# A change to a kernel

A Trainium2 kernel in raw Bass. Each change is traced through the code before it is run; then its result is given, and at the end why.

## The inputs

The reference program's inputs, by name, type and shape:

~~~text
x: float32 [8, 64, 1024]
ctx_2048: float32 [8, 1601, 1024]
mask_BxSx4224_bf0: bool [8, 64, 2112]
L0_xattn_wq: float32 [1024, 1024]
L0_xattn_wk: float32 [1024, 1024]
L0_xattn_wv: float32 [1024, 1024]
L0_xattn_wo: float32 [1024, 1024]
L0_attn_w_qkv: float32 [3072, 1024]
L0_attn_w_out: float32 [1024, 1024]
L0_ffn_Wg: float32 [8, 1024, 1024]
L0_ffn_Wu: float32 [8, 1024, 1024]
L0_ffn_Wd: float32 [8, 1024, 1024]
L0_ffn_Wr: float32 [1024, 8]
L0_ffn_temperature: float32 [1]
~~~

## The kernel

This version passes the check below. Parts that the changes do not touch are left out, as marked.

~~~python
import concourse.bass as bass
from concourse import mybir
from contextlib import ExitStack
F32 = mybir.dt.float32
F32R = mybir.dt.float32r
BF16 = mybir.dt.bfloat16
I32 = mybir.dt.int32
ALU = mybir.AluOpType
ACT = mybir.ActivationFunctionType
AX = mybir.AxisListType
P = 128
B, QL, D, KV = 8, 64, 1024, 1601
C = D // P
# ... lines 14 to 17 left out
HALF = 512
UNIT = 2048
RING = 4
AHEAD = RING - 1
MORE_RAW = 2
KFULL = 3 * HALF
KREM = KV - KFULL
KTAIL = KREM + 1
# ... lines 26 to 28 left out
FULL, KEY_LAST, VALUE_LAST, BLOCK = "full", "key_last", "value_last", "block"
def attention_units():
    blocks = iter(range(C))
    def stretch(what, b, extra):
        for u in range(7):
            yield what, b, u
            if u == (4 if what == "keys" else 2) and extra:
                yield "block", None, next(blocks)
    units = list(stretch("keys", 0, True))
    for s in range(B):
        if s + 1 < B:
            units += stretch("keys", s + 1, s < 6)
        units += stretch("values", s, s == 0)
    assert next(blocks, None) is None
    return units
ATTENTION = attention_units()
U_Q, U_K = 0, 4
U_KEYS0 = 8
U_WO = U_KEYS0 + len(ATTENTION)
LATE = 6
HALVES = {("keys", 7, 3): 0, ("keys", 7, 5): 1, ("values", 6, 0): 2, ("values", 6, 2): 3, ("values", 6, 6): 4,
          ("values", 7, 1): 5}
U_QKV = U_WO + 4
# ... lines 52 to 55 left out
W_FFN = U_FFN - U_WO + W_WO
# ... lines 57 to 77 left out
def released():
    silent, table = 0, []
    def unit(sem, value):
        nonlocal silent
        if sem is None:
# ... lines 83 to 95 left out
    for what, b, u in ATTENTION:
        if what == "block":
            unit("block_ready", u + 1)
        elif what == "keys":
# ... lines 100 to 113 left out
def landing_slots():
    slots, counts, before, used, last = [], [], [], {}, {}
    for k in range(U_FFN + NE * PER_EXPERT):
        if U_KEYS0 <= k < U_WO:
            slot = (k - U_KEYS0) % (RING + MORE_RAW)
        else:
            slot = k % RING
        before.append(last.get(slot, -1))
        last[slot] = k
# ... lines 123 to 126 left out
class Steps:
    def __init__(self, engine, sem):
        self.engine, self.sem, self.n, self.k, self.i, self.per = engine, sem, 0, 0, 0, 0
# ... lines 130 to 132 left out
    def wait(self):
        self.engine.wait_ge(self.sem, self.n + self.k + self.per * self.i)
    def loop(self, i, per):
        self.n, self.k, self.i, self.per = self.n + self.k, 0, i, per
    def end(self, turns):
        assert self.k == self.per, (self.k, self.per)
        self.n, self.k, self.i, self.per = self.n + self.per * turns, 0, 0, 0
def perceiver_block(nc, x_d, ctx_d, keys_d, tail_d, w_d, wr_d, temp_d, ident_d, rope_d, route_d, count_d, out_d):
    with ExitStack() as ctx:
        def sb(name, shape, dt=F32):
            return ctx.enter_context(nc.sbuf_tensor(name, shape, dt))
        def sem(name):
            return ctx.enter_context(nc.semaphore(name))
        new_k_d = nc.dram_tensor("new_keys_t", (B, P, C * QL), F32).ap()
        x_mid_d = nc.dram_tensor("x_mid", (P, TT * D), F32).ap()
        x_norm_d = nc.dram_tensor("x_norm", (TOK, D), F32).ap()
        ps = ctx.enter_context(nc.psum_tensor("ps", [P, 8, HALF], F32))
        raw = sb("raw", [P, RING, UNIT])
        hi = sb("hi", [P, RING, UNIT], F32R)
        lo = sb("lo", [P, RING, UNIT], F32R)
        xq = sb("xq", [P, (B + 1) * C * QL])
        act_hi = sb("act_hi", [P, C, TOK], F32R)
        act_lo = sb("act_lo", [P, C, TOK], F32R)
        ident = sb("ident", [P, P])
        ident = ident[:, :]
        wr_hi = sb("wr_hi", [P, C, NE], F32R)
        wr_lo = sb("wr_lo", [P, C, NE], F32R)
        eps = sb("eps", [P, 1])
        stats = sb("stats", [P, TT, 2, 6])
        mv = sb("mv", [P, TT, 2])
        std = sb("std", [P, TT])
        rstd = sb("rstd", [P, TT])
        small = sb("small", [P, 15, TT * NE])
        item_w = sb("item_w", [P, TT, ITEMS])
        item_slot = sb("item_slot", [P, TT, ITEMS])
        meta = sb("meta", [P, 1 + MORE], I32)
        x = xq[:, 0:TT * D].rearrange("p (t d) -> p t d", t=TT)
        q = xq[:, :].rearrange("p (b c n) -> p b c n", b=B + 1, c=C)
        x_loaded = [sem(f"x_loaded{t}") for t in range(TT)]
        x_reloaded = sem("x_reloaded")
        x_mid_stored = sem("x_mid_stored")
        x_mid_loaded = [sem(f"x_mid_loaded{t}") for t in range(TT)]
        ident_loaded = sem("ident_loaded")
        router_loaded = sem("router_loaded")
        temp_loaded = sem("temp_loaded")
        landed = [sem(f"landed{s}") for s in range(RING + MORE_RAW)]
        new_landed = sem("new_landed")
        block_ready = sem("block_ready")
        block_copied = sem("block_copied")
        block_turned = sem("block_turned")
        new_v_copied = sem("new_v_copied")
        scaled_ready = sem("scaled_ready")
        new_p_ready = sem("new_p_ready")
        new_p_copied = sem("new_p_copied")
        early_copied = sem("early_copied")
        late_p_cleared = sem("late_p_cleared")
        late_ready = sem("late_ready")
        late_hi = sem("late_hi")
# ... lines 191 to 196 stand in the diff
        dve_step = sem("dve_step")
        eps_set = sem("eps_set")
        stats_ready = sem("stats_ready")
        std_ready = sem("std_ready")
        xn_ready = sem("xn_ready")
        ln_hi = sem("ln_hi")
        ln_turned = sem("ln_turned")
        ln_lo = sem("ln_lo")
        v_copied = sem("v_copied")
        kv_stored = [sem(f"kv_stored{s}") for s in range(2)]
        q_hi_done = sem("q_hi_done")
        q_split = sem("q_split")
        s_ready = sem("s_ready")
        lorow_ready = sem("lorow_ready")
        s_evac = sem("s_evac")
        negmax_ready = sem("negmax_ready")
        p_ready = sem("p_ready")
        pt_ready = sem("pt_ready")
        pt_hi_done = sem("pt_hi_done")
        pt_split = sem("pt_split")
        o_ready = sem("o_ready")
        rinv_ready = sem("rinv_ready")
        twice_built = sem("twice_built")
        o_norm = sem("o_norm")
        ot_ready = sem("ot_ready")
        ot_hi_done = sem("ot_hi_done")
        ot_split = sem("ot_split")
        tq_ready = sem("tq_ready")
        tq_evac = sem("tq_evac")
        hs_ready = sem("hs_ready")
        hs_used = sem("hs_used")
        hs_shifted = sem("hs_shifted")
        hs_exp = sem("hs_exp")
        hp_ready = sem("hp_ready")
        hpt_ready = sem("hpt_ready")
        hpt_evac = sem("hpt_evac")
        ho_ready = sem("ho_ready")
        ho_hi = sem("ho_hi")
        ho_split = sem("ho_split")
        wr_hi_done = sem("wr_hi_done")
        wr_split = sem("wr_split")
        logits_ready = sem("logits_ready")
# ... lines 239 to 273 left out
        with ExitStack() as phase:
# ... lines 275 to 279 left out
            new_v = pb("new_v", [P, TT, D])
# ... lines 281 to 294 left out
        with ExitStack() as phase:
            qk = pb("qk", [P, TT, 2 * D])
            sc = pb("head_scores", [P, 2, D])
# ... lines 298 to 305 left out
        with ExitStack() as phase:
            with ExitStack() as early:
                def eb(name, shape, dt=F32):
                    return early.enter_context(nc.sbuf_tensor(name, shape, dt))
                rows = eb("rows", [P, NT, D])
                y = eb("y", [P, NT, D])
                sel = eb("sel", [P, TT, CAP], BF16)
                token_w = eb("token_w", [P, TT, ITEMS, LIST], BF16)
                item_list = eb("item_list", [P, TT, LIST], BF16)
                listed = eb("listed", [P, NT, LIST])
                slot_token = eb("slot_token", [P, NT])
                slot_w = eb("slot_w", [P, NT])
                source = eb("source", [P, NT], I32)
                target = eb("target", [P, 2, NT], I32)
                target_w = eb("target_w", [P, NT])
                count_b = eb("count_b", [P, 3, P], BF16)
                member_b = eb("member_b", [P, TT * NE], BF16)
            pb("qk_space", [P, TT, 2 * D])
            h_hi = pb("h_hi", [P, C, H_COLS], F32R)
            h_lo = pb("h_lo", [P, C, H_COLS], F32R)
            pb("front_end", [P, 4 * D - 2 * C * H_COLS])
            count_c = pb("count_c", [P, 2 * P])
            earlier, ones = count_c[:, 0:P], count_c[:, P:2 * P]
            earlier_b, later_b, ones_b = (count_b[:, j, :] for j in range(3))
            route_c = pb("route_c", [P, ROUTE])
            places = route_c[:, 0:CAP]
            expert_ids = route_c[:, CAP:CAP + NE]
            earlier_expert = route_c[:, CAP + NE:CAP + NE + NE * NE]
            token_id, token_p, token_t = (route_c[:, CAP + NE + NE * NE + j * TT:CAP + NE + NE * NE + (j + 1) * TT]
                                          for j in range(3))
        gate_up = xq[:, 0:4 * CAP].rearrange("p (s j n) -> p s j n", s=2, j=2)
        spare = xq[:, TT * D:TT * D + 2 * TT * NE * NE].rearrange("p (s n) -> p s n", s=2)
        logits_t = xq[0:NE, TT * D:TT * D + TOK]
        xg = act_hi
        def xn_rows(n, t):
            if n == 2 and t >= 2:
                return qkt[:, :, :].rearrange("p (s c) n -> p s (c n)", s=2)[:, t - 2, :]
            return xn1[:, t, :] if n == 0 else xn2[:, t % 2, :]
        v = x
        free = released()
        release = {"gu_ready": gu_ready, "y_ready": y_ready, "out_ready": out_ready, "unit_used": unit_used,
                   "s_ready": s_ready, "o_ready": o_ready, "block_ready": block_ready}
        assert len(free) == U_FFN + NE * PER_EXPERT
        slots, counts, before = landing_slots()
        def raw_of(k):
            slot = slots[k] if k < len(slots) else k % RING
            return raw[:, slot, :] if slot < RING else raw_more[:, slot - RING, :]
        def landing(k):
            if k < len(slots):
# ... lines 355 to 367 stand in the diff
                    load(k, keys_d[b, u])
                    return
                whole = raw_of(k)[:, 0:C * (KTAIL + QL)]
                load(k, tail_d[b].rearrange("p c n -> p (c n)"), dst=whole[:, 0:C * KTAIL])
                if b == 0:
                    for j in range(2):
                        sp.wait_ge(kv_stored[j], 16 * 4)
                sp.dma_start(whole[:, C * KTAIL:], new_k_d[b]).then_inc(new_landed, 16)
            def load_values(k, b, u):
                if u < 6:
                    load(k, ctx_d[b, 2 * P * u:2 * P * (u + 1), :].rearrange("(p j) d -> p j d", j=2),
                         dst=raw_of(k).rearrange("p (j d) -> p j d", j=2))
                else:
                    load(k, ctx_d[b, KFULL:KV, :], dst=raw_of(k)[0:KREM, 0:D])
            def load_block(k, f):
                load(k, w_d[W_V + f // 2, :, (f % 2) * D:(f % 2 + 1) * D], dst=raw_of(k)[:, 0:D])
            for t in range(TT):
                sp.dma_start(x[:, t, :], x_d[t * P:(t + 1) * P, :]).then_inc(x_loaded[t], 16)
                if t == 0:
                    sp.dma_start(ident, ident_d).then_inc(ident_loaded, 16)
                if t == 1:
                    load(0, w_d[0])
            for k in range(1, RING):
                load(k, w_d[k])
            sp.dma_start(wr_raw[:, :, :], wr_d).then_inc(router_loaded, 16)
            sp.dma_start(temp, temp_d).then_inc(temp_loaded, 16)
            for k in range(RING, U_KEYS0):
                load(k, w_d[k])
            for n, (what, b, u) in enumerate(ATTENTION):
                if what == "keys":
                    load_keys(U_KEYS0 + n, b, u)
                elif what == "values":
                    load_values(U_KEYS0 + n, b, u)
                else:
                    load_block(U_KEYS0 + n, u)
            for k in range(RING):
                load(U_WO + k, w_d[W_WO + k])
            with sp.Fori(0, (U_FFN + NE * PER_EXPERT - U_WO) // RING - 1) as i:
                for k in range(RING):
                    load(U_WO + RING + k, w_d[4 * i + (W_WO + RING + k)], RING, i)
            sp.wait_ge(meta_ready, 1)
            more = sp.value_load(meta[0:1, 0:1], min_val=0, max_val=MORE)
            with sp.If(more > 0):
                with sp.Fori(0, more) as j:
                    e = sp.value_load(meta[0:1, bass.ds(j + 1, 1)], min_val=0, max_val=NE - 1)
                    for k in range(PER_EXPERT):
                        load(U_FFN + NE * PER_EXPERT + k, w_d[PER_EXPERT * e + (W_FFN + k)], PER_EXPERT, j)
            sp.wait_ge(scattered, 64 * NE + 16)
        @block.gpsimd
        def _(pool):
            for f in range(C):
# ... lines 419 to 424 stand in the diff
            pool.wait_ge(ot_split, B - LATE)
            pool.dma_start(rope_c[:, :], rope_d).then_inc(rope_loaded, 16)
            pool.wait_ge(xn_ready, 2 * TT)
            pool.dma_start(x_mid_d, xq[:, 0:TT * D]).then_inc(x_mid_stored, 16)
            pool.wait_ge(x_mid_stored, 16)
            for t in range(TT):
                pool.wait_ge(ho_ready, t + 1)
                pool.dma_start(x[:, t, :], x_mid_d[:, t * D:(t + 1) * D]).then_inc(x_mid_loaded[t], 16)
            pool.wait_ge(ho_split, TT)
            pool.dma_start(route_c[:, :], route_d).then_inc(route_loaded, 16)
            pool.dma_start(count_c[:, :], count_d).then_inc(count_loaded, 16)
            for t in range(TT):
                pool.wait_ge(xn_ready, 2 * TT + t + 1)
                pool.dma_start(x_norm_d[t * P:(t + 1) * P, :], xn_rows(2, t)).then_inc(x_norm_stored, 16)
            pool.dma_start(out_d.rearrange("(t p) d -> p t d", p=P), x[:, :, :]).then_inc(scattered, 16)
            def gather(e):
                pool.wait_ge(list_ready, e + 1)
                pool.sem_inc(pool_passed, 1)
                pool.wait_ge(x_norm_stored, 16 * TT)
                for n in range(NT):
                    pool.indirect_dma_start(rows[0:R, n, :], None, x_norm_d,
                                            bass.IndirectOffsetOnAxis(ap=source[0:R, n:n + 1], axis=0))\
                        .then_inc(gathered[n], 16)
            def scatter(e, parts=((0, 0), (0, 1), (1, 0), (1, 1))):
                for g, n in parts:
                    pool.wait_ge(y_done, 4 * e + (2 * g + n + 2))
                    pool.sem_inc(pool_passed, 1)
                    pool.wait_ge(scattered, 16)
                    pool.indirect_dma_start(out_d.rearrange("t (g d) -> (t g) d", g=2),
                                            bass.IndirectOffsetOnAxis(ap=target[0:R, g, n:n + 1], axis=0),
                                            y[0:R, n, g * HALF:(g + 1) * HALF], None, compute_op=ALU.add)\
                        .then_inc(scattered, 16)
            gather(0)
            for e in range(NE):
                if e + 1 < NE:
                    gather(e + 1)
                    scatter(e)
            scatter(NE - 1, ((0, 0), (0, 1), (1, 0)))
            pool.wait_ge(meta_ready, 1)
            more = pool.value_load(meta[0:1, 0:1], min_val=0, max_val=MORE)
            scatter(NE - 1, ((1, 1),))
            with pool.If(more > 0):
                with pool.Fori(0, more) as j:
                    gather(j + NE)
                    scatter(j + NE)
                    pool.wait_ge(scattered, 64 * j + (64 * (NE + 1) + 16))
        TURN_BANK = 2
        LIST_BANK = 5
        SUM_AT = (NCH - 8) * QL + 8
        FIRST_BANK = 7
        Y_BANK = (0, 2)
        GU_BANK = (0, 6)
        LN_BANK = 4
        LOGITS_BANK = 3
        LOGITS_T_BANK = 2
        TQ_BANK, S_BANK, HO_BANK = 2, 6, 4
        P_BANK = (6, 6, 2, 6)
        TAIL_AT = (NCH - 1 - 8) * QL
        BLOCK_BANK, LATE_BANK, NEW_V_BANK, NEW_P_BANK = 3, 3, 4, 5
        def scores_at(j, rows):
# ... lines 485 to 517 stand in the diff
                kind = kind_of(k)
                at, value = landing(k)
                act.wait_ge(at, 16 * (per // RING) * i + value)
                if kind == KEY_LAST:
                    act.wait_ge(new_landed, 16 * (ATTENTION[k - U_KEYS0][1] + 1))
                if used:
                    act.wait_ge(*used)
                elif k >= RING:
                    name, value = free[k - RING + per]
                    grows = free[k - RING + 2 * per][1] - value
                    act.wait_ge(release[name], grows * i + (value - grows) if per else value)
                if kind == KEY_LAST:
                    (hi_a, hi_b), (raw_a, raw_b) = tail_parts(hi, k), tail_parts(raw, k)
                    act.activation(hi_a, raw_a, ACT.Copy)
                    act.activation(hi_b, raw_b, ACT.Copy).then_inc(hi_done, 1)
                    return
                act.activation(part(hi, k, kind), part(raw, k, kind), ACT.Copy).then_inc(hi_done, 1)
            def deviation(n, t):
                act.wait_ge(stats_ready, TT * n + t + 1)
                act.activation(std[:, t:t + 1], mv[:, t, 1:2], ACT.Sqrt, bias=eps[:, 0:1]).then_inc(std_ready, 1)
            def transposed_hi(n, t):
                for h in range(2):
                    j = 2 * t + h
                    act.wait_ge(ln_turned, 2 * TT * n + j + 1)
                    act.activation(act_hi[:, 4 * h:4 * h + 4, t * P:(t + 1) * P],
                                   ps[:, LN_BANK + j % 4, :].rearrange("p (c n) -> p c n", c=4),
                                   ACT.Copy).then_inc(ln_hi, 1)
            def logits_copy(t):
                act.wait_ge(logits_summed, t + 1)
                act.activation(logits_t[:, t * P:(t + 1) * P], ps[0:NE, LOGITS_T_BANK, t * P:(t + 1) * P],
                               ACT.Copy).then_inc(logits_out, 1)
            def norm(n):
                for t in range(TT):
                    if t > 0:
                        transposed_hi(n, t - 1)
                    deviation(n, t)
                if n == 2:
                    logits_copy(0)
                    act.activation(small[:, 14, 29:30], eps[:, :], ACT.Exp).then_inc(y_done, 1)
                    logits_copy(1)
                transposed_hi(n, TT - 1)
            act.wait_ge(eps_set, 1)
# ... lines 560 to 576 left out
            def score_rows(s, j):
                at = j * HALF if j < 3 else KFULL - 1
                w = HALF if j < 3 else KTAIL + QL
# ... lines 580 to 620 left out
            def late(h):
                act.wait_ge(late_ready, h + 1)
                act.activation(half_tile(act_hi, h), ps[:, LATE_BANK, :].rearrange("p (c n) -> p c n", c=4),
# ... lines 624 to 633 left out
            def attention():
                copied = 0
                for n, (what, b, u) in enumerate(ATTENTION):
                    split(U_KEYS0 + n + AHEAD)
                    if n > 0 and ATTENTION[n - 1][0] == "block":
                        block_copy(ATTENTION[n - 1][2])
                    if what == "keys":
# ... lines 641 to 643 left out
                        if u == 0 and copied < blocks_before(n):
# ... lines 645 to 657 left out
                    elif what == "values":
# ... lines 659 to 664 left out
                        if u == 2 and copied < blocks_before(n):
# ... lines 666 to 673 left out
                    before_this = HALVES.get(ATTENTION[n - 1])
                    if before_this is not None:
                        late(before_this)
                assert copied == C
            for k in range(U_Q, U_KEYS0):
                split(k + AHEAD)
                if k == U_KEYS0 - 3:
# ... lines 681 to 684 left out
            split(U_WO + 3)
# ... lines 686 to 761 left out
                    act.wait_ge(rows_turned, 4 * e + (b + 1))
                    act.activation(xg[:, 2 * b:2 * b + 2, 0:CAP],
                                   ps[:, TURN_BANK + b, 0:2 * CAP].rearrange("p (c n) -> p c n", c=2),
                                   ACT.Copy).then_inc(xg_hi, 1)
            def item(e, u0, first, more):
                if first:
                    for k in range(AHEAD):
                        split(u0 + k, PER_EXPERT, e)
                    turned_hi(e)
                for k in range(PER_EXPERT):
                    if more or k + AHEAD < PER_EXPERT:
                        split(u0 + k + AHEAD, PER_EXPERT, e, used=(gu_ready, 8 * e + 1) if k == 0 else None)
                    if k < 8:
                        bank = GU_BANK[k % 2]
                        act.wait_ge(gu_ready, 8 * e + (k + 1))
                        if k >= 2:
                            act.wait_ge(h_split, 8 * e + (k - 1))
                        act.activation(gate_up[:, k % 2, :, :], ps[:, bank:bank + 2, CAP:2 * CAP],
                                       ACT.Copy).then_inc(gu_copied, 1)
                        act.wait_ge(gu_added, 8 * e + (k + 1))
                        act.activation(gate_up[:, k % 2, 0, :], gate_up[:, k % 2, 0, :], ACT.Silu).then_inc(silu_done, 1)
                    if k == 7 and more:
                        turned_hi(e + 1)
                    if k in (9, 11):
                        g = (k - 9) // 2
                        act.wait_ge(target_ready, e + 1)
                        for n in range(NT):
                            act.wait_ge(y_ready, 4 * e + (2 * g + n + 1))
                            act.activation(y[0:R, n, g * HALF:(g + 1) * HALF], ps[0:R, Y_BANK[g] + n, :], ACT.Copy,
                                           scale=target_w[0:R, n:n + 1]).then_inc(y_done, 1)
            turned_hi(0)
            act.wait_ge(scattered, 16)
            with act.Fori(0, NE - 1) as e:
                item(e, U_FFN, False, True)
            item(NE - 1, U_FFN, False, False)
            act.wait_ge(meta_ready, 1)
            more = act.value_load(meta[0:1, 0:1], min_val=0, max_val=MORE)
            with act.If(more > 0):
                with act.Fori(0, more) as j:
                    item(j + NE, U_FFN, True, False)
        @block.vector
        def _(dve):
# ... lines 804 to 815 stand in the diff
                steps.done(dve.bn_stats(stats[:, t, h, :], x[:, t, h * HALF:(h + 1) * HALF]))
            def moments(t, first=0):
                for h in range(first, 2):
                    half_stats(t, h)
                steps.wait()
                dve.bn_aggr(mv[:, t, :], stats[:, t, :, :].rearrange("p h n -> p (h n)")).then_inc(stats_ready, 1)
            def normalise(n, t):
                dve.wait_ge(std_ready, TT * n + t + 1)
                steps.done(dve.reciprocal(rstd[:, t:t + 1], std[:, t:t + 1]))
                steps.wait()
                if t >= 2 and n == 1:
                    dve.wait_ge(ln_turned, 2 * TT * n + 2 * (t - 2) + 2)
                dve.tensor_scalar(xn_rows(n, t), x[:, t, :], mv[:, t, 0:1], rstd[:, t:t + 1],
                                  ALU.subtract, ALU.mult).then_inc(xn_ready, 1)
            def transposed_lo(n, t):
                for h in range(2):
                    j = 2 * t + h
                    to = (slice(None), slice(4 * h, 4 * h + 4), slice(t * P, (t + 1) * P))
                    dve.wait_ge(ln_hi, 2 * TT * n + j + 1)
                    dve.tensor_tensor(act_lo[to], ps[:, LN_BANK + j % 4, :].rearrange("p (c n) -> p c n", c=4),
                                      act_hi[to], ALU.subtract).then_inc(ln_lo, 1)
            dve.memset(eps[:, :], EPS).then_inc(eps_set, 1)
            for t in range(2):
                dve.wait_ge(x_loaded[t], 16)
                moments(t)
            normalise(0, 0)
            normalise(0, 1)
            split(0)
            transposed_lo(0, 0)
            transposed_lo(0, 1)
            for t in range(2, TT):
                dve.wait_ge(x_loaded[t], 16)
                moments(t)
            normalise(0, 2)
            normalise(0, 3)
            split(1)
            transposed_lo(0, 2)
            transposed_lo(0, 3)
            split(2)
            dve.wait_ge(wr_hi_done, 1)
            dve.tensor_tensor(wr_lo[:, :, :], wr_raw[:, :, :], wr_hi[:, :, :], ALU.subtract).then_inc(wr_split, 1)
            def q_lo(s):
                dve.wait_ge(q_hi_done, s + 1)
                dve.tensor_tensor(qs[:, s % 2, :, QL:P], q[:, s, :, :], qs[:, s % 2, :, 0:QL],
                                  ALU.subtract).then_inc(q_split, 1)
            def score_add(s, j):
                rows = rows_of_step(s)
                w = HALF if j < 3 else KTAIL + QL
# ... lines 864 to 874 left out
            def weights_lo(s):
                for h, (a, e) in enumerate(((0, 8), (8, NCH - 1))):
                    dve.wait_ge(pt_hi_done, 2 * s + h + 1)
                    dve.tensor_tensor(pt[:, a:e, QL:P], ps[:, 4 + h, 0:(e - a) * QL].rearrange("p (k n) -> p k n", n=QL),
                                      pt[:, a:e, 0:QL], ALU.subtract).then_inc(pt_split, 1)
# ... lines 880 to 884 left out
            def turned_lo(s):
# ... lines 886 to 888 left out
                dve.tensor_tensor(act_lo[to], ps[:, 6, :].rearrange("p (c n) -> p c n", c=C), act_hi[to],
                                  ALU.subtract).then_inc(ot_split, 1)
            def late(h):
                dve.wait_ge(late_hi, h + 1)
                dve.tensor_tensor(half_tile(act_lo, h), ps[:, LATE_BANK, :].rearrange("p (c n) -> p c n", c=4),
                                  half_tile(act_hi, h), ALU.subtract).then_inc(late_split, 1)
            def attention():
                for n, (what, b, u) in enumerate(ATTENTION):
                    split(U_KEYS0 + n + AHEAD)
                    if what == "keys":
# ... lines 899 to 907 left out
                    elif what == "values":
# ... lines 909 to 916 left out
                    before_this = HALVES.get(ATTENTION[n - 1])
                    if before_this is not None:
# ... lines 919 to 925 left out
            for k in range(U_Q, U_KEYS0):
# ... lines 927 to 937 left out
                if k == U_KEYS0 - 2:
# ... lines 939 to 941 left out
            split(U_WO + 3)
# ... lines 943 to 969 left out
            def rope(g, t, i):
# ... lines 971 to 983 left out
                dve.tensor_tensor(qk[:, t, bass.ds(i * D + g * HALF, HALF)], a, b, ALU.add).then_inc(evacuated, 1)
# ... lines 985 to 992 left out
            def heads_scores(t):
# ... lines 994 to 1001 left out
                dve.tensor_tensor(s3, s3, hmx.unsqueeze(2).to_broadcast([P, H, DH]),
                                  ALU.subtract).then_inc(hs_shifted, 1)
# ... lines 1004 to 1012 left out
            def heads_out(t):
                dve.wait_ge(ho_hi, t + 1)
                to = [a[:, :, t * P:(t + 1) * P].rearrange("p c (b n) -> p b c n", b=2) for a in (act_lo, act_hi)]
                dve.tensor_tensor(to[0], ps[:, HO_BANK:HO_BANK + 2, :].rearrange("p b (c n) -> p b c n", c=C), to[1],
                                  ALU.subtract).then_inc(ho_split, 1)
# ... lines 1018 to 1058 left out
            dve.tensor_tensor(later_b, ones, earlier, ALU.subtract)
# ... lines 1060 to 1070 left out
            dve.scalar_tensor_tensor(out=sm(4), in0=sm(3), scalar=CENTER, in1=sm(8),
                                     op0=ALU.subtract, op1=ALU.max).then_inc(dist_ready, 1)
# ... lines 1073 to 1094 left out
            dep(dve.tensor_tensor(sm3(2), rank3, sm3(1), ALU.subtract))
# ... lines 1096 to 1118 left out
            def three_parts(items, rest):
                w = item_w[:, :, items]
                dep(dve.tensor_copy(token_w[:, :, items, 2], w))
                dep(dve.tensor_tensor(rest, w, token_w[:, :, items, 2], ALU.subtract))
                dep(dve.tensor_copy(token_w[:, :, items, 3], rest))
                dep(dve.tensor_tensor(token_w[:, :, items, 4], rest, token_w[:, :, items, 3], ALU.subtract))
# ... lines 1125 to 1138 left out
            def overflow():
# ... lines 1140 to 1150 left out
                for a in range(2):
                    steps.done(dve.tensor_scalar(over[:, a, :, :], item_slot[:, :, 0:NE], float(CAP * (a + 1)), None,
                                                 ALU.subtract))
# ... lines 1154 to 1188 left out
            def turned_lo(e):
                for b in range(4):
                    dve.wait_ge(xg_hi, 4 * e + (b + 1))
                    dve.tensor_tensor(xg[:, 2 * b:2 * b + 2, CAP:2 * CAP],
                                      ps[:, TURN_BANK + b, 0:2 * CAP].rearrange("p (c n) -> p c n", c=2),
                                      xg[:, 2 * b:2 * b + 2, 0:CAP], ALU.subtract).then_inc(xg_done, 1)
            def item(e, u0, first, more):
                if first:
                    for k in range(AHEAD):
                        split(u0 + k, PER_EXPERT, e)
                    build_list(e, bass.ds(e, 1))
                    take_list(e)
                    turned_lo(e)
                take_target(e)
                for k in range(PER_EXPERT):
                    if more or k + AHEAD < PER_EXPERT:
                        split(u0 + k + AHEAD, PER_EXPERT, e)
                    if k < 8:
                        bank, both = GU_BANK[k % 2], gate_up[:, k % 2, :, :]
                        gate, up = both[:, 0, :], both[:, 1, :]
                        dve.wait_ge(gu_copied, 8 * e + (k + 1))
                        dve.tensor_tensor(both, ps[:, bank:bank + 2, 0:CAP], both, ALU.add).then_inc(gu_added, 1)
                        dve.wait_ge(silu_done, 8 * e + (k + 1))
                        steps.done(dve.tensor_tensor(gate, up, gate, ALU.mult))
                        steps.wait()
                        steps.done(dve.tensor_copy(h_hi[:, k, 0:CAP], gate))
                        steps.wait()
                        dve.tensor_tensor(h_lo[:, k, 0:CAP], gate, h_hi[:, k, 0:CAP],
                                          ALU.subtract).then_inc(h_split, 1)
                    if k == 1 and more:
                        build_list(e + 1, bass.ds(e + 1, 1))
                    if k == 3 and more:
                        take_list(e + 1)
                    if k == 7 and more:
                        turned_lo(e + 1)
                    if k == 8 and not more and not first:
                        overflow()
            turned_lo(0)
            with dve.Fori(0, NE - 1) as e:
                steps.loop(e, 22)
                item(e, U_FFN, False, True)
                steps.end(NE - 1)
            item(NE - 1, U_FFN, False, False)
            more = dve.value_load(meta[0:1, 0:1], min_val=0, max_val=MORE)
            with dve.If(more > 0):
                with dve.Fori(0, more) as j:
                    steps.loop(j, 22)
                    item(j + NE, U_FFN, True, False)
                    steps.end(0)
# ... lines 1238 to 1244 stand in the diff
                return pe.matmul(out, a_lo, b_hi, start=False, stop=last)
            def norm(n, t):
                if n == 0 and t == 0:
                    pe.wait_ge(ident_loaded, 16)
                pe.wait_ge(xn_ready, TT * n + t + 1)
                for h in range(2):
                    j = 2 * t + h
                    if j >= 4:
                        pe.wait_ge(ln_lo, 2 * TT * n + j - 3)
                    for c in range(4):
                        ins = pe.transpose(ps[:, LN_BANK + j % 4, c * P:(c + 1) * P],
                                           xn_rows(n, t)[:, (4 * h + c) * P:(4 * h + c + 1) * P], ident)
                    ins.then_inc(ln_turned, 1)
            def stationary_unit(k, out, wait, per=0, i=0):
                unit_ready(k, per, i)
                for j in range(2):
                    wait(j)
                    for c in range(C):
                        at = slice(j * D + c * P, j * D + (c + 1) * P)
                        ins = three(ps[:, out(j), :], hi[:, k % RING, at], lo[:, k % RING, at],
                                    act_hi[:, c, :], act_lo[:, c, :], c == 0, c == C - 1)
                    yield ins
            def projection(u0, base, first_bank=4, per=0, i=0, out_per=0, before=lambda half, t: None):
                for g in range(2):
                    bank = (first_bank + 4 * g) % 8
                    for half in range(2):
                        k = u0 + 2 * g + half
                        ins = None
                        unit_ready(k, per, i)
                        for t in range(TT):
                            if g == 0:
                                before(half, t)
                            if half == 0:
                                pe.wait_ge(evacuated, base + 4 * g + t - 7 + out_per * i)
                            for c in range(4):
                                cc = 4 * half + c
                                rows = slice(t * P, (t + 1) * P)
                                cols = slice(c * HALF, (c + 1) * HALF)
                                ins = three(ps[:, bank + t, :], act_hi[:, cc, rows], act_lo[:, cc, rows],
                                            hi[:, k % RING, cols], lo[:, k % RING, cols], cc == 0, cc == C - 1)
                            if half == 1:
# ... lines 1286 to 1288 left out
            def chunk(u0, out, g, t, bank):
                for half in range(2):
                    k = u0 + 2 * g + half
                    unit_ready(k)
                    for c in range(4):
# ... lines 1294 to 1296 left out
                        ins = three(ps[:, bank, :], act_hi[:, cc, rows], act_lo[:, cc, rows],
                                    hi[:, k % RING, cols], lo[:, k % RING, cols], cc == 0, cc == C - 1)
                ins.then_inc(out_ready, 1)
            def half_tokens(j, h):
                cols = slice(h * TOK // 2, (h + 1) * TOK // 2)
                for c in range(C):
                    at = slice(j * D + c * P, j * D + (c + 1) * P)
                    ins = three(ps[:, j, cols], hi[:, 0, at], lo[:, 0, at], act_hi[:, c, cols], act_lo[:, c, cols],
# ... lines 1305 to 1317 left out
            for k in range(1, U_KEYS0):
# ... lines 1319 to 1323 left out
            def score_block(s, u, k):
# ... lines 1325 to 1337 left out
                w = HALF if u < 6 else KTAIL + QL
                for c in range(n):
                    cc = 4 * (u % 2) + c
                    for b, buf in enumerate((hi, lo)):
                        ins = pe.matmul(scores_at(j, slice(0, P)), qs[:, s % 2, cc, :], buf[:, k % RING, c * w:(c + 1) * w],
# ... lines 1343 to 1352 left out
            def turn_weights(s):
                pe.wait_ge(p_ready, s + 1)
                for kc in range(NCH - 1):
                    n = P if kc < 12 else KREM
# ... lines 1357 to 1399 left out
            def value_block(f, k):
# ... lines 1401 to 1405 left out
                for c in range(C):
                    at = slice(c * P, (c + 1) * P)
                    ins = three(ps[:, BLOCK_BANK, :], hi[:, k % RING, at], lo[:, k % RING, at],
# ... lines 1409 to 1419 left out
            def values(s, u, k):
# ... lines 1421 to 1431 left out
                for j in range(2 if u < 6 else 1):
                    kc = 2 * u + j
                    rows = slice(0, P if kc < 12 else KREM)
                    for h in range(2):
                        at = slice(j * D + h * HALF, j * D + (h + 1) * HALF)
                        for b, buf in enumerate((hi, lo)):
                            ins = pe.matmul(ps[:, 6 + h, :], pt[rows, kc, :], buf[rows, k % RING, at],
# ... lines 1439 to 1443 left out
            def attention():
                turned_blocks = 0
                for n, (what, b, u) in enumerate(ATTENTION):
                    k = U_KEYS0 + n
                    if what == "block":
                        value_block(u, k)
                    elif what == "keys":
# ... lines 1451 to 1461 left out
                    else:
# ... lines 1463 to 1466 left out
                        if u in (1, 6) and turned_blocks < blocks_before(n):
# ... lines 1468 to 1472 left out
                    if (what, b, u) in HALVES:
                        late(HALVES[what, b, u])
# ... lines 1475 to 1478 left out
            for t in range(TT):
# ... lines 1480 to 1483 left out
                chunk(U_WO, O_WO, 0, t, t)
            for t in range(TT):
                pe.wait_ge(evacuated, O_WO + t + 1)
                chunk(U_WO, O_WO, 1, t, t)
# ... lines 1488 to 1495 left out
            def heads_t(t):
# ... lines 1497 to 1502 left out
                for w in range(2):
                    for c in range(C):
                        ins = pe.transpose(ps[:, TQ_BANK + 2 * w + c // 4, (c % 4) * P:(c % 4 + 1) * P],
                                           qk[:, t, w * D + c * P:w * D + (c + 1) * P], ident)
# ... lines 1507 to 1658 left out
            def item(e, u0, first, more):
# ... lines 1660 to 1664 left out
                for f in range(8):
# ... lines 1666 to 1672 left out
                    for j in range(2):
                        for c in range(C):
                            if f == 0 and j == 0 and c % 2 == 0:
                                pe.wait_ge(xg_done, 4 * e + (c // 2 + 1))
                            at = slice(j * D + c * P, j * D + (c + 1) * P)
                            out = ps[:, GU_BANK[f % 2] + j, 0:2 * CAP]
                            if c == C - 1:
                                pe.matmul(out[:, 0:CAP], lo[:, k % RING, at], xg[:, c, 0:CAP], start=False, stop=False)
                            ins = pe.matmul(out, hi[:, k % RING, at], xg[:, c, 0:2 * CAP], start=c == 0, stop=c == C - 1)
                            if c < C - 1:
                                pe.matmul(out[:, 0:CAP], lo[:, k % RING, at], xg[:, c, 0:CAP], start=False, stop=False)
# ... lines 1684 to 1689 left out
                for g in range(2):
                    for half in range(2):
# ... lines 1692 to 1699 left out
                        for n in range(NT):
                            for c in range(4):
# ... lines 1702 to 1704 left out
                                ins = three(ps[:, Y_BANK[g] + n, :], h_hi[:, cc, rows_of], h_lo[:, cc, rows_of],
                                            hi[:, k % RING, cols], lo[:, k % RING, cols], cc == 0, cc == C - 1)
# ... lines 1707 to 1725 left out
def kernel(**inputs):
# ... lines 1727 to 1730 left out
    def stationary(w):
        return w.reshape(C, P, -1, P).transpose(2, 1, 0, 3).reshape(-1, P, D)
# ... lines 1733 to 1737 left out
    qkv = g["L0_attn_w_qkv"].reshape(4, 3, D // 4, D)
# ... lines 1739 to 1741 left out
    units += [moving(qkv[:, n].reshape(D, D).T) for n in (0, 2, 1)]
# ... lines 1743 to 1748 left out
    in_pairs = context[:, :KFULL].reshape(B, 6, P, 2, D).transpose(0, 1, 3, 2, 4).reshape(B, KFULL, D)
    keys = in_pairs.reshape(B, 3, HALF, 2, 4, P).transpose(0, 1, 3, 5, 4, 2).reshape(B, 6, P, UNIT)
    tail = context[:, KFULL - 1:].reshape(B, KTAIL, C, P).transpose(0, 3, 2, 1)
# ... lines 1752 to 1769 left out
    arrays = {
        "x_in": g["x"].reshape(TOK, D),
        "context": context,
        "keys": keys,
# ... lines 1774 to 1784 left out
    args = [nc.dram_tensor(k, v.shape, F32, kind="ExternalInput").ap() for k, v in arrays.items()]
    out = nc.dram_tensor("out", (TOK, D), F32, kind="ExternalOutput").ap()
    perceiver_block(nc, *args, out)
    r = _run(nc, [arrays], core_ids=[0])
    return r.results[0]["out"].reshape(B, QL, D)
~~~

## The check

Each version is built for the chip and then run in the instruction-level simulator with its race detector on. The run must end, and the outputs must be finite and agree with the reference within bounds. A version can fail by a data race, a semaphore race, a deadlock, NaN or inf, wrong values, a read of memory that it has not written, or a refusal by the build. The simulator fills memory that was never written with NaN and refuses most reads of bytes that still belong to an earlier tile.

## Change 1, to the kernel above

~~~diff
--- before.py
+++ after.py
@@ -191,6 +191,7 @@
         late_split = sem("late_split")
         hi_done = sem("hi_done")
         lo_done = sem("lo_done")
+        tail_lo = sem("tail_lo")
         unit_used = sem("unit_used")
         out_ready = sem("out_ready")
         evacuated = sem("evacuated")
@@ -355,13 +356,45 @@
                 return landed[slots[k]], 16 * counts[k]
             u = k - PER_EXPERT
             return landed[slots[u]], 16 * (counts[u] + PER_EXPERT // RING)
+        def part(buf, k, kind):
+            whole = raw_of(k) if buf is raw else buf[:, k % RING, :]
+            if kind == KEY_LAST:
+                return whole[:, 0:C * (KTAIL + QL)]
+            if kind == VALUE_LAST:
+                return whole[0:KREM, 0:D]
+            if kind == BLOCK:
+                return whole[:, 0:D]
+            return whole
+        def half_tile(buf, h):
+            return buf[:, 4 * (h % 2):4 * (h % 2) + 4, (h // 2) * P:(h // 2 + 1) * P]
+        def blocks_before(n):
+            return sum(what == "block" for what, _, _ in ATTENTION[:n])
+        def tail_parts(buf, k):
+            whole = part(buf, k, KEY_LAST)
+            if buf is raw:
+                return (whole[:, 0:C * KTAIL].rearrange("p (c n) -> p c n", c=C),
+                        whole[:, C * KTAIL:].rearrange("p (c n) -> p c n", c=C))
+            by_chunk = whole.rearrange("p (c n) -> p c n", c=C)
+            return by_chunk[:, :, 0:KTAIL], by_chunk[:, :, KTAIL:]
+        def tails_before(k):
+            return sum(kind_of(m) in (KEY_LAST, VALUE_LAST) for m in range(U_KEYS0, min(k, U_WO)))
+        def kind_of(k):
+            if not U_KEYS0 <= k < U_WO:
+                return FULL
+            what, b, u = ATTENTION[k - U_KEYS0]
+            if what == "block":
+                return BLOCK
+            return FULL if u < 6 else (KEY_LAST if what == "keys" else VALUE_LAST)
         block = ctx.enter_context(nc.Block())
         @block.sync
         def _(sp):
             def load(k, src, per=0, i=0, dst=None):
                 last = before[k] if k < len(slots) else k - RING
                 if last >= 0:
-                    sp.wait_ge(lo_done, last + 1 + per * i)
+                    if kind_of(last) in (KEY_LAST, VALUE_LAST):
+                        sp.wait_ge(tail_lo, tails_before(last + 1))
+                    else:
+                        sp.wait_ge(lo_done, last + 1 - tails_before(last) + per * i)
                 sp.dma_start(raw_of(k) if dst is None else dst, src).then_inc(landing(k)[0], 16)
             def load_keys(k, b, u):
                 if u < 6:
@@ -419,6 +452,19 @@
                 pool.wait_ge(evacuated, O_QK + C + f + 1)
                 pool.dma_start(new_k_d[:, :, f * QL:(f + 1) * QL].rearrange("b p n -> p b n"),
                                kvs[:, f % 2, :].rearrange("p (b n) -> p b n", b=B)).then_inc(kv_stored[f % 2], 16)
+            for n in range(len(ATTENTION)):
+                k = U_KEYS0 + n
+                kind = kind_of(k)
+                if kind not in (KEY_LAST, VALUE_LAST):
+                    continue
+                pool.wait_ge(hi_done, k + 1)
+                if kind == KEY_LAST:
+                    (lo_a, lo_b), (raw_a, raw_b), (hi_a, hi_b) = (tail_parts(a, k) for a in (lo, raw, hi))
+                    pool.tensor_tensor(lo_a, raw_a, hi_a, ALU.subtract)
+                    pool.tensor_tensor(lo_b, raw_b, hi_b, ALU.subtract).then_inc(tail_lo, 1)
+                else:
+                    pool.tensor_tensor(part(lo, k, kind), part(raw, k, kind), part(hi, k, kind),
+                                       ALU.subtract).then_inc(tail_lo, 1)
             pool.wait_ge(q_split, B)
             pool.wait_ge(o_ready, B)
             pool.dma_start(x[:, :, :], x_d.rearrange("(t p) d -> p t d", p=P)).then_inc(x_reloaded, 16)
@@ -485,33 +531,6 @@
             return ps[rows, j, 0:HALF] if j < 3 else ps[rows, 5, TAIL_AT:TAIL_AT + KTAIL + QL]
         def rows_of_step(s):
             return slice(QL * (s % 2), QL * (s % 2 + 1))
-        def part(buf, k, kind):
-            whole = raw_of(k) if buf is raw else buf[:, k % RING, :]
-            if kind == KEY_LAST:
-                return whole[:, 0:C * (KTAIL + QL)]
-            if kind == VALUE_LAST:
-                return whole[0:KREM, 0:D]
-            if kind == BLOCK:
-                return whole[:, 0:D]
-            return whole
-        def half_tile(buf, h):
-            return buf[:, 4 * (h % 2):4 * (h % 2) + 4, (h // 2) * P:(h // 2 + 1) * P]
-        def blocks_before(n):
-            return sum(what == "block" for what, _, _ in ATTENTION[:n])
-        def tail_parts(buf, k):
-            whole = part(buf, k, KEY_LAST)
-            if buf is raw:
-                return (whole[:, 0:C * KTAIL].rearrange("p (c n) -> p c n", c=C),
-                        whole[:, C * KTAIL:].rearrange("p (c n) -> p c n", c=C))
-            by_chunk = whole.rearrange("p (c n) -> p c n", c=C)
-            return by_chunk[:, :, 0:KTAIL], by_chunk[:, :, KTAIL:]
-        def kind_of(k):
-            if not U_KEYS0 <= k < U_WO:
-                return FULL
-            what, b, u = ATTENTION[k - U_KEYS0]
-            if what == "block":
-                return BLOCK
-            return FULL if u < 6 else (KEY_LAST if what == "keys" else VALUE_LAST)
         @block.scalar
         def _(act):
             def split(k, per=0, i=0, used=None):
@@ -804,12 +823,9 @@
             steps = Steps(dve, dve_step)
             def split(k, per=0, i=0):
                 kind = kind_of(k)
+                if kind in (KEY_LAST, VALUE_LAST):
+                    return
                 dve.wait_ge(hi_done, k + 1 + per * i)
-                if kind == KEY_LAST:
-                    (lo_a, lo_b), (raw_a, raw_b), (hi_a, hi_b) = (tail_parts(a, k) for a in (lo, raw, hi))
-                    dve.tensor_tensor(lo_a, raw_a, hi_a, ALU.subtract)
-                    dve.tensor_tensor(lo_b, raw_b, hi_b, ALU.subtract).then_inc(lo_done, 1)
-                    return
                 dve.tensor_tensor(part(lo, k, kind), part(raw, k, kind), part(hi, k, kind),
                                   ALU.subtract).then_inc(lo_done, 1)
             def half_stats(t, h):
@@ -1238,7 +1254,10 @@
         @block.tensor
         def _(pe):
             def unit_ready(k, per=0, i=0):
-                pe.wait_ge(lo_done, k + 1 + per * i)
+                if kind_of(k) in (KEY_LAST, VALUE_LAST):
+                    pe.wait_ge(tail_lo, tails_before(k + 1))
+                else:
+                    pe.wait_ge(lo_done, k + 1 - tails_before(k) + per * i)
             def three(out, a_hi, a_lo, b_hi, b_lo, first, last):
                 pe.matmul(out, a_hi, b_hi, start=first, stop=False)
                 pe.matmul(out, a_hi, b_lo, start=False, stop=False)
~~~

### Trace

1. The diff, in order.
   - One semaphore, `tail_lo`, is added.
   - `part`, `half_tile`, `blocks_before`, `tail_parts` and `kind_of` move above the Block, and `tails_before` is new.
   - `load` on SP picks `tail_lo` or a reduced `lo_done` count.
   - The Pool queue gets a loop over the attention tails, reading `raw` and `hi` and writing `lo`, between the `kv_stored` DMAs and the `q_split` wait.
   - The old helpers are removed before the scalar block.
   - The vector `split` returns early for tails, dropping its `hi_done` wait, its subtractions and its `lo_done` increment.
   - `unit_ready` on PE picks between the two semaphores. No PSUM bank or buffer size changes.

2. Names. The moved helpers use `raw`, `raw_more` through `raw_of`, `RING` and `ATTENTION`. All are called after definition, since the new place precedes `nc.Block()`. ACT still reaches `part`, `tail_parts` and `kind_of` in the same enclosing scope.

3. Number of units. `stretch` gives 16 × 7 = 112 units. Blocks come from keys 0, keys 1 to 6 and values 0, which is 8, so ATTENTION has 120 entries and U_WO = 128. The tails (u = 6) number 16. The first is n = 7, k = 15 (keys 0 has a block after u 4), the second n = 15, k = 23, and the last n = 119, k = 127.

4. Do the reduced `lo_done` counts match? DVE increments once for each non-tail unit, in order.
   - k = 14: `tails_before(14)` = 0, the wait is 15, and units 0 to 14 give 15.
   - k = 16: one tail precedes, so the wait is 16; units 0 to 14 and 16 give 16.
   - k = 128: the wait is 129 − 16 = 113, and 112 earlier non-tail units plus itself give 113.
   - Beyond U_WO, `min(k, U_WO)` holds the deduction at 16, while `per * i` grows by 4 or `PER_EXPERT` as the vector increments do. Those units are all FULL.

   The count is exact in the loops as well.

5. Does `tail_lo` match? Pool walks the same n order and increments once per tail: on the second subtraction for KEY_LAST, on the only one for VALUE_LAST. PE waits `tails_before(k + 1)`: k = 15 gives 1, k = 23 gives 2, k = 127 gives 16. Pool is the sole incrementer of `tail_lo`, and DVE remains the only printed incrementer of `lo_done`, so no wait can be met by a foreign increment.

6. Could the raw slot of a tail be reloaded early? k = 15 sits in slot (15 − 8) % 6 = 1, and the next user is k = 21. `load(21)` has `last` = 15 and waits `tail_lo` ≥ 1. That increment follows Pool's read of `raw`, which followed `hi_done` ≥ 16, hence ACT's read too. A slot last used by a non-tail waits for that unit's own vector increment. For k = 128 to 131 the slots 0 to 3 were last used by n = 114 to 117, not tails. The final tail n = 119 lies in slot 5, in `raw_more`.

7. Could that last `raw_more` read by Pool meet a later phase's reuse of the space? The read is no longer in DVE's queue. PE waits `tail_lo` ≥ 16 in unit 127 before its last value matmuls, and output-projection results come from later PE work. ACT or DVE writes that wait for those PE results therefore follow Pool's read. The allocation and some consumers are left out; the printed path through `o_ready` and `out_ready` carries the order.

8. `lo` overwrites. Pool writes `lo[:, 3]` for k = 15. The previous content, unit 11, is read by PE. ACT's split of 15 waits `release[...]` for `free[11]` before `hi_done` reaches 16, and Pool waits for exactly 16. In reverse, DVE writes slot 3 for unit 19 after `hi_done` ≥ 20, and ACT gave that only after PE's release of unit 15, which needed `tail_lo` ≥ 1. The same path protects `hi[:, 3]` from ACT while Pool reads it. Both directions close without DVE order.

9. Two Pool instructions with one increment. `lo_a` covers columns 0:66 of each 130-column chunk and `lo_b` 66:130, so they are disjoint and neither reads the other. The Trainium skill's GPSIMD page says that consecutive Pool instructions are no barrier between cores. Each core, however, begins N+1 only after its own share of N, and the increment comes when all eight finish the second with writes drained. The first is then complete as well. Neither reads Pool output, so the cross-core hazard does not arise.

10. Landed data. Pool never waits on `landed` or `new_landed`. ACT waits both before reading raw for the tail, and its increment of `hi_done` carries that to Pool. The next `new_landed` DMA is issued after SP passes `lo_done` counts of units beyond the previous tail; those imply `hi_done` beyond it and so ACT's `new_landed` wait. Increments do not mix across turns.

11. Can Pool's queue order deadlock? The loop sits after the `kvs` stores, whose `evacuated` counts come from units before attention. SP's key tail for b = 0 waits `kv_stored` 64 on each, issued ahead of the loop. Inside the loop only `hi_done` is awaited; ACT needs the landings and PE releases of earlier units. The following waits, `q_split` 8 and `o_ready` 8, then x_reload and `ot_split`, are late: `o_ready` 8 itself needs the final tail. Nothing printed needs a later Pool instruction before unit 127, so no cycle appears.

12. Operand rules. All operands are SBUF, which Pool may read and write; no PSUM is touched. Key tails are [128, 8, 66] and [128, 8, 64]; 8 × 130 = 1040 fits in 2048. Value tails are [65, 1024] from partition 0, within Pool's elementwise reach. Dtypes are F32 minus F32R into F32R, as DVE had. The Trainium skill gives elementwise fp32 on GPSIMD but does not state F32R output there; a refusal or odd rounding is a residual risk. `lo` is a small correction, so its rounding hardly matters.

13. DVE neighbours. The early return removes a `hi_done` wait only where nothing is then read; each later split waits its own larger count. `Steps` uses `dve_step`, untouched. Direct `lo_done` waits in omitted code cannot be checked; the printed consumers are both converted.

14. Weighing. No fault follows from the printed lines. The riskiest new access is Pool's read and write of the tail slots outside DVE order, closed by `pool.wait_ge(hi_done, k + 1)` before and by PE's and SP's `tail_lo` waits after. The forecast is a pass, with doubt left on F32R output on Pool.

Verdict before the run: it passes the check (chance of passing: 85 in 100).

### Result

The version passed the check. It also gave the right result on a Trainium2 chip.

## Why change 1 passed

A near version failed with a semaphore race:

~~~text
SemaphoreRace: DVE (I-2398) increments semaphore 133:lo_done from 15 to 16 and is not ordered after SP (I-93)'s wait for it >= 13, which can be met by DVE (I-2389) (incremented it to 13) and also by this update: on hardware the wait may pass after either.
~~~

From that version to this one:

~~~diff
--- before.py
+++ after.py
@@ -378,5 +378,5 @@
             return by_chunk[:, :, 0:KTAIL], by_chunk[:, :, KTAIL:]
         def tails_before(k):
-            return sum(kind_of(m) in (KEY_LAST, VALUE_LAST) for m in range(U_KEYS0, k))
+            return sum(kind_of(m) in (KEY_LAST, VALUE_LAST) for m in range(U_KEYS0, min(k, U_WO)))
         def kind_of(k):
             if not U_KEYS0 <= k < U_WO:
@@ -392,7 +392,8 @@
                 last = before[k] if k < len(slots) else k - RING
                 if last >= 0:
-                    if not per and kind_of(last) in (KEY_LAST, VALUE_LAST):
+                    if kind_of(last) in (KEY_LAST, VALUE_LAST):
                         sp.wait_ge(tail_lo, tails_before(last + 1))
-                    sp.wait_ge(lo_done, last + 1 + per * i)
+                    else:
+                        sp.wait_ge(lo_done, last + 1 - tails_before(last) + per * i)
                 sp.dma_start(raw_of(k) if dst is None else dst, src).then_inc(landing(k)[0], 16)
             def load_keys(k, b, u):
@@ -824,5 +825,4 @@
                 kind = kind_of(k)
                 if kind in (KEY_LAST, VALUE_LAST):
-                    dve.sem_inc(lo_done, 1)
                     return
                 dve.wait_ge(hi_done, k + 1 + per * i)
@@ -1257,5 +1257,6 @@
                 if kind_of(k) in (KEY_LAST, VALUE_LAST):
                     pe.wait_ge(tail_lo, tails_before(k + 1))
-                pe.wait_ge(lo_done, k + 1 + per * i)
+                else:
+                    pe.wait_ge(lo_done, k + 1 - tails_before(k) + per * i)
             def three(out, a_hi, a_lo, b_hi, b_lo, first, last):
                 pe.matmul(out, a_hi, b_hi, start=first, stop=False)
~~~

The weak place is the `lo_done` count once DVE skips the tails. DVE now adds to it only with `ALU.subtract).then_inc(lo_done, 1)`, and both waits use `last + 1 - tails_before(last)` and `k + 1 - tails_before(k)`. Unit 14 needs 15, unit 16 needs 16, and unit 128 needs 113, each met exactly.

The near version kept the full count by `dve.sem_inc(lo_done, 1)` in the tail's early return. The message's step from 15 to 16 matches tail unit 15, and the wait for 13 is likely load 18, whose `last` is 12. A bare increment is sequencer work. The Trainium skill's PSUM page says that the sequencer waits only for earlier instructions to be dispatched, not completed. The increment could therefore count before unit 12's subtraction completes and meet 13 too soon, letting the DMA overwrite `raw_more` under that read (harm on a chip: not run). The deciding rule follows from the message and that page: an increment that a wait does not count, but by which the wait can also be met, must be ordered after that wait or after the increments that the wait counts, and the bare increment was ordered after neither.

The tails themselves are ordered by `pool.wait_ge(hi_done, k + 1)` before Pool's reads. `tail_lo`, raised on Pool's last subtraction, orders SP and PE after them. ACT reuses `hi` behind PE's release.

The trace in hindsight. The forecast was right. Steps 4 and 5 decided it, with step 8 for the `lo` slots. Recounted: 120 attention units, 16 tails, 112 other units before 128, and load 21 after unit 15 all agree. Step 4 proved the counts but did not ask whether each increment marks a completion; the near run shows that this matters. Steps 7, 8 and 11 rest partly on left-out lines: `raw_more`'s allocation, `released`, and the producers of `o_ready` and `evacuated`. The result settles the doubt in step 12 about F32R output on Pool, and on the chip too. It also shows no deadlock from Pool's new queue order and no fault from direct `lo_done` waits in unseen code.

To carry over. When part of a counted stream moves to another engine, recount every wait on both semaphores. Check that no bare sequencer increment fills the gap unless it is ordered after each wait that does not count it, or after the increments that such a wait counts, since it can count before earlier datapath work on that queue has completed.
